# A change to a kernel

A Trainium2 kernel in raw Bass. Each change is traced through the code before it is run; then its result is given, and at the end why.

## The reference

~~~python
import numpy as np
import jax
import jax.numpy as jnp
def _softmax(x, axis=-1):
    return jax.nn.softmax(x, axis=axis)
def _gelu(x):
    return jax.nn.gelu(x, approximate=True)
def _silu(x):
    return jax.nn.silu(x)
def _sigmoid(x):
    return jax.nn.sigmoid(x)
def _layernorm(x, axis=-1, eps=1e-05):
    m = jnp.mean(x, axis=axis, keepdims=True)
    v = jnp.var(x, axis=axis, keepdims=True)
    return (x - m) / jnp.sqrt(v + eps)
def _scatter_add(tgt, idx, src, axis=0):
    return tgt.at[idx].add(src)
def _segment_sum(src, seg, n):
    return jax.ops.segment_sum(src, seg, n)
kernel_name = 'mk_adaln_d1_jaxref_r8_7c9596'
def setup_inputs(seed: int=0):
    np.random.seed(seed)
    _w = jnp.asarray
    def _L0_attn_setup():
        import jax, jax.numpy as jnp
        import numpy as np
        D_MODEL = 128
        N_HEADS = 16
        D_HEAD = D_MODEL // N_HEADS
        B, T = (2, 256)
        EPS = 1e-05
        key = jax.random.key(seed)
        ks = jax.random.split(key, 5)
        s = 1.0 / np.sqrt(D_MODEL)
        return {'x': jax.random.normal(ks[0], (B, T, D_MODEL), dtype=jnp.float32), 'W_q': jax.random.normal(ks[1], (D_MODEL, D_MODEL), dtype=jnp.float32) * s, 'W_k': jax.random.normal(ks[2], (D_MODEL, D_MODEL), dtype=jnp.float32) * s, 'W_v': jax.random.normal(ks[3], (D_MODEL, D_MODEL), dtype=jnp.float32) * s, 'W_o': jax.random.normal(ks[4], (D_MODEL, D_MODEL), dtype=jnp.float32) * s, 'gn_weight': jnp.ones((D_MODEL,), dtype=jnp.float32), 'gn_bias': jnp.zeros((D_MODEL,), dtype=jnp.float32)}
    _L0_attn_in = _L0_attn_setup()
    def _L0_ffn_setup():
        import jax, jax.numpy as jnp
        import numpy as np
        B, S, H = (8, 128, 128)
        FF = 512
        E = 8
        TOP_K = 2
        LN_EPS = 1e-12
        def _layernorm(x, w, b):
            mu = jnp.mean(x, axis=-1, keepdims=True)
            var = jnp.mean(jnp.square(x - mu), axis=-1, keepdims=True)
            return (x - mu) * jax.lax.rsqrt(var + LN_EPS) * w + b
        key = jax.random.key(seed)
        ks = jax.random.split(key, 8)
        sc_h = 1.0 / np.sqrt(H)
        sc_ff = 1.0 / np.sqrt(FF)
        return {'hidden_states': jax.random.normal(ks[0], (B, S, H), jnp.float32), 'router_w': jax.random.normal(ks[1], (E, H), jnp.float32) * sc_h, 'router_b': jnp.zeros((E,), jnp.float32), 'w1': jax.random.normal(ks[2], (E, FF, H), jnp.float32) * sc_h, 'b1': jax.random.normal(ks[3], (E, FF), jnp.float32) * 0.01, 'w2': jax.random.normal(ks[4], (E, H, FF), jnp.float32) * sc_ff, 'b2': jax.random.normal(ks[5], (E, H), jnp.float32) * 0.01, 'ln_w': jnp.ones((H,), jnp.float32), 'ln_b': jnp.zeros((H,), jnp.float32)}
    _L0_ffn_in = _L0_ffn_setup()
    _L0_c = _w((lambda *s: np.random.randn(*s).astype(np.float32) * 0.05)(4, 128))
    _L0_wmod = _w((lambda *s: np.random.randn(*s).astype(np.float32) * 0.05)(128, 6 * 128) * 128 ** (-0.5))
    _d = {'L0_attn_x': _L0_attn_in['x'], 'L0_attn_W_q': _L0_attn_in['W_q'], 'L0_attn_W_k': _L0_attn_in['W_k'], 'L0_attn_W_v': _L0_attn_in['W_v'], 'L0_attn_W_o': _L0_attn_in['W_o'], 'L0_attn_gn_weight': _L0_attn_in['gn_weight'], 'L0_attn_gn_bias': _L0_attn_in['gn_bias'], 'L0_ffn_router_w': _L0_ffn_in['router_w'], 'L0_ffn_router_b': _L0_ffn_in['router_b'], 'L0_ffn_w1': _L0_ffn_in['w1'], 'L0_ffn_b1': _L0_ffn_in['b1'], 'L0_ffn_w2': _L0_ffn_in['w2'], 'L0_ffn_b2': _L0_ffn_in['b2'], 'L0_ffn_ln_w': _L0_ffn_in['ln_w'], 'L0_ffn_ln_b': _L0_ffn_in['ln_b'], 'L0_c': _L0_c, 'L0_wmod': _L0_wmod}
    _x0 = _d['L0_attn_x']
    _d['L0_attn_x'] = jax.random.normal(jax.random.fold_in(jax.random.key(seed), 1), (4, 1024, 128), dtype=_x0.dtype)
    del _x0
    return _d
def reference(L0_attn_x, L0_attn_W_q, L0_attn_W_k, L0_attn_W_v, L0_attn_W_o, L0_attn_gn_weight, L0_attn_gn_bias, L0_ffn_router_w, L0_ffn_router_b, L0_ffn_w1, L0_ffn_b1, L0_ffn_w2, L0_ffn_b2, L0_ffn_ln_w, L0_ffn_ln_b, L0_c, L0_wmod):
    def _L0_attn_ref(x, W_q, W_k, W_v, W_o, gn_weight, gn_bias):
        import jax, jax.numpy as jnp
        import numpy as np
        D_MODEL = 128
        N_HEADS = 16
        D_HEAD = D_MODEL // N_HEADS
        B, T = (2, 256)
        EPS = 1e-05
        b, t, dm = x.shape
        h, dh = (N_HEADS, D_HEAD)
        gammas = 1.0 - 2.0 ** (-5.0 - jnp.arange(h, dtype=jnp.float32))
        q = (x @ W_q.T).reshape(b, t, h, dh)
        k = (x @ W_k.T).reshape(b, t, h, dh)
        v = (x @ W_v.T).reshape(b, t, h, dh)
        idx = jnp.arange(t)
        diff = idx[:, None] - idx[None, :]
        pow_ = jnp.maximum(diff, 0).astype(jnp.float32)
        decay = jnp.where(diff >= 0, gammas[:, None, None] ** pow_, 0.0)
        scale = jnp.sqrt(jnp.float32(dh))
        attn = jnp.einsum('bihd,bjhd->bhij', q, k) * decay[None] / scale
        y = jnp.einsum('bhij,bjhd->bihd', attn, v)
        mean = y.mean(axis=(1, 3), keepdims=True)
        var = y.var(axis=(1, 3), keepdims=True)
        yn = (y - mean) / jnp.sqrt(var + EPS)
        yn = yn.reshape(b, t, dm) * gn_weight + gn_bias
        return yn @ W_o.T
    def _L0_ffn_ref(hidden_states, router_w, router_b, w1, b1, w2, b2, ln_w, ln_b):
        import jax, jax.numpy as jnp
        import numpy as np
        B, S, H = (8, 128, 128)
        FF = 512
        E = 8
        TOP_K = 2
        LN_EPS = 1e-12
        def _layernorm(x, w, b):
            mu = jnp.mean(x, axis=-1, keepdims=True)
            var = jnp.mean(jnp.square(x - mu), axis=-1, keepdims=True)
            return (x - mu) * jax.lax.rsqrt(var + LN_EPS) * w + b
        b, s, h = hidden_states.shape
        flat = hidden_states.reshape(-1, h)
        logits = flat @ router_w.T + router_b
        topk_vals, topk_idx = jax.lax.top_k(logits, TOP_K)
        topk_w = jax.nn.softmax(topk_vals, axis=-1)
        out = jnp.zeros_like(flat)
        n_exp = w1.shape[0]
        for e in range(n_exp):
            cw = jnp.sum(jnp.where(topk_idx == e, topk_w, 0.0), axis=-1)
            y = jax.nn.gelu(flat @ w1[e].T + b1[e], approximate=False)
            y = y @ w2[e].T + b2[e]
            out = out + y * cw[:, None]
        out = out.reshape(b, s, h) + hidden_states
        return _layernorm(out, ln_w, ln_b)
    x = L0_attn_x
    mod = (_silu(L0_c) @ L0_wmod).reshape(L0_c.shape[0], 6, 1, -1)
    sa, ca, ga, sb, cb, gb = (mod[:, 0], mod[:, 1], mod[:, 2], mod[:, 3], mod[:, 4], mod[:, 5])
    ga = (2 * (ga >= 0) - 1) * jnp.maximum(jnp.abs(ga), 0.25)
    gb = (2 * (gb >= 0) - 1) * jnp.maximum(jnp.abs(gb), 0.25)
    h = _layernorm(x, axis=-1) * (1 + ca) + sa
    x = x + ga * _L0_attn_ref(h, L0_attn_W_q, L0_attn_W_k, L0_attn_W_v, L0_attn_W_o, L0_attn_gn_weight, L0_attn_gn_bias)
    h = _layernorm(x, axis=-1) * (1 + cb) + sb
    x = x + gb * _L0_ffn_ref(h, L0_ffn_router_w, L0_ffn_router_b, L0_ffn_w1, L0_ffn_b1, L0_ffn_w2, L0_ffn_b2, L0_ffn_ln_w, L0_ffn_ln_b)
    return x
_drawn_inputs = setup_inputs
def setup_inputs(seed=0):
    import zlib
    import numpy as np
    out = dict(_drawn_inputs(seed))
    spreads = {'L0_attn_gn_weight': (1.0, 0.2),
     'L0_attn_gn_bias': (0.0, 0.312),
     'L0_ffn_router_b': (0.0, 0.371),
     'L0_ffn_ln_w': (1.0, 0.2),
     'L0_ffn_ln_b': (0.0, 0.359)}
    factors = {'L0_ffn_b1': 49.789, 'L0_ffn_b2': 34.184}
    for name, (base, spread) in spreads.items():
        noise = np.random.default_rng([zlib.crc32(name.encode()), seed]).standard_normal(out[name].shape)
        drawn = base * np.exp(spread * noise) if base else spread * noise
        out[name] = jnp.asarray(drawn.astype(out[name].dtype))
    for name, factor in factors.items():
        out[name] = (out[name] * factor).astype(out[name].dtype)
    return out
~~~

## The kernel

This version passes the check below. Parts that the changes do not touch are left out, as marked.

~~~python
from contextlib import ExitStack
import numpy as np
import concourse.bass as bass
from concourse import mybir
F32 = mybir.dt.float32
I32 = mybir.dt.int32
ACT = mybir.ActivationFunctionType
ALU = mybir.AluOpType
AX = mybir.AxisListType
P = 128
HEADS = 16
DH = P // HEADS
BATCHES = 4
# ... lines 14 to 22 stand in the diff
TOKENS = TILES * P
TOP_K = 2
SLOTS = 256
NS = SLOTS // P
REGION = TOKENS + SLOTS
NOWHERE = 8 * TOKENS
ROW = P + 2
WIDE = 4
RING = 4
STEPS = TOP_K * TOKENS // SLOTS + EXPERTS - 1
ROUNDS = -(-STEPS // RING)
LAST_ROUND = STEPS - RING * (ROUNDS - 1)
EPS = 1e-5
# ... lines 36 to 58 stand in the diff
        "token": np.arange(P)[:, None] + P * np.arange(TILES)[None, :],
        "rank": np.tile(np.arange(EXPERTS, 0, -1.0)[None, :], (P, 1)),
        "decay": decay,
    }
    return {k: np.ascontiguousarray(v, np.float32) for k, v in tables.items()}
def plan_tables():
    e = np.arange(EXPERTS)
    tables = {
        "fill": np.tile(SLOTS * np.arange(TOKENS // SLOTS), EXPERTS),
        "upto": (e[None, :] <= e[:, None]).ravel(),
        "step": np.repeat(np.arange(STEPS), EXPERTS),
        "index": np.arange(STEPS),
        "start": REGION * e,
    }
    return {k: np.ascontiguousarray(v, np.float32) for k, v in tables.items()}
# ... lines 74 to 76 left out
def offsets(widths):
    at, out = 0, {}
    for name, n in widths:
        out[name] = (at, at + n)
        at += n
    return out, at
def build(nc, x, weights, consts, experts, plan, out):
# ... lines 84 to 88 left out
    with ExitStack() as ctx:
        def sb(name, cols, parts=P, dtype=F32):
            return ctx.enter_context(nc.sbuf_tensor(name, [parts, cols], dtype))
# ... lines 92 to 95 left out
        def const(name):
            return CONST[:, const_at[name][0]:const_at[name][1]]
        def wgt(name):
            return WGT[:, weight_at[name][0]:weight_at[name][1]]
        X = sb("X", TILES * P)
        YT = sb("YT", TILES * P)
        ROWS = [sb(f"ROWS_{k}", TILES * ROW) for k in range(TOP_K)]
        stat = sb("stat", TILES * 6)
        ystat = sb("ystat", TILES * 6)
        xstat = sb("xstat", TILES * 6)
        mean1, rstd1 = sb("mean1", TILES), sb("rstd1", TILES)
        mean2, rstd2 = sb("mean2", TILES), sb("rstd2", TILES)
        var = sb("var", TILES)
        half = sb("half", TILES)
        minus_half = sb("minus_half", TILES)
        silu = sb("silu", 3 * BATCHES)
        silu_bc = sb("silu_bc", BATCHES * P)
        shiftT, scaleT = sb("shiftT", TILES), sb("scaleT", TILES)
        MOD = sb("MOD", BATCHES * 4 * P)
        gate = sb("gate", 2 * BATCHES * P)
        WOG = sb("WOG", BATCHES * P)
# ... lines 117 to 119 left out
        h0 = [sb(f"h0_{p}", P) for p in range(2)]
        hT = [sb(f"hT_{p}", P) for p in range(2)]
        QK = [sb(f"QK_{p}", 2 * P) for p in range(2)]
        Qm = [sb(f"Qm_{p}", HEADS * P) for p in range(2)]
# ... lines 124 to 132 stand in the diff
        h2t = [sb(f"h2t_{g}", WIDE * P) for g in range(2)]
        BE = TPB * EXPERTS
        route = sb("route", 4 * BE)
        CHOSEN = sb("CHOSEN", BE)
        CHOSEN_BEFORE = sb("CHOSEN_BEFORE", EXPERTS)
        chosen_sum = sb("chosen_sum", EXPERTS)
        topv = sb("topv", 4 * TPB)
        slotf = sb("slotf", TOP_K * TPB)
        SLOT = sb("SLOT", TOP_K * TILES, dtype=I32)
# ... lines 142 to 147 left out
        IN = [sb(f"IN_{r}", NS * ROW) for r in range(RING)]
        EW = [sb(f"EW_{r}", EXPERT_COLS) for r in range(RING)]
        DEST = [sb(f"DEST_{p}", NS, dtype=I32) for p in range(2)]
        INT = [sb(f"INT_{p}", SLOTS) for p in range(2)]
# ... lines 152 to 158 stand in the diff
        BB, QB, KB, YB = bank[0], bank[1], bank[2], bank[3]
        TB = QB[:, 2 * P:3 * P]
        SC = bank[4:8]
        x_loaded = [sem(f"x_loaded{b}") for b in range(BATCHES)]
        decay_loaded, gm_read = sem("decay_loaded"), sem("gm_read")
        const_loaded, wgt_loaded = sem("const_loaded"), sem("wgt_loaded")
        dve_chain, act_step, pool_step, silu_ready = sem("dve_chain"), sem("act_step"), sem("pool_step"), sem("silu_ready")
        tick_done = sem("tick_done")
        var_ready, rstd_ready = sem("var_ready"), sem("rstd_ready")
        mod_ready, mod_read = sem("mod_ready"), sem("mod_read")
        h0_ready, h0T_ready, hT_ready = sem("h0_ready"), sem("h0T_ready"), sem("hT_ready")
        qk_ps, qk_ready, kv_ready, qm_ready = sem("qk_ps"), sem("qk_ready"), sem("kv_ready"), sem("qm_ready")
        qm2_ready = sem("qm2_ready")
        kvs_ready, qd_ready = sem("kvs_ready"), sem("qd_ready")
        sc_ready, p_ready = sem("sc_ready"), sem("p_ready")
        u_ready, um_ready, s_ready = sem("u_ready"), sem("um_ready"), sem("s_ready")
        y_ready, YT_ready = sem("y_ready"), sem("YT_ready")
# ... lines 176 to 194 left out
        fin_a, fin_b, fin_ready, stored = sem("fin_a"), sem("fin_b"), sem("fin_ready"), sem("stored")
        block = ctx.enter_context(nc.Block())
        def need(eng, s, value):
            if isinstance(value, int) and value <= 0:
# ... lines 199 to 211 stand in the diff
                if stage:
                    stages(stage, t)
        def stages(stage, t):
            if isinstance(t, int):
# ... lines 216 to 218 left out
        def expert_loop(eng, step):
            for r in range(RING):
                step(r, r)
            with eng.Fori(1, ROUNDS - 1) as turn:
# ... lines 223 to 226 left out
        def cols(tensor, t, n=P):
            return tensor[:, t * n:(t + 1) * n] if isinstance(t, int) else tensor[:, bass.ds(t * n, n)]
        def last_tile(t):
            return isinstance(t, int) and t == TILES - 1
        def near_end(t):
            return isinstance(t, int) and t >= TILES - 2
        @block.sync
        def _(sp):
# ... lines 235 to 261 left out
            sp.wait_ge(scattered, 16 * TOP_K * TILES)
# ... lines 263 to 265 left out
            back_v = returned.rearrange("(k g n p) d -> g p k n d", k=TOP_K, n=WIDE, p=P)
            out_v = out.rearrange("b (g n p) d -> (b g) p n d", n=WIDE, p=P)
            def load_back(g):
                need(sp, sum_a, g - 3)
                dst = BACK[g % 4].rearrange("p (k n d) -> p k n d", k=TOP_K, d=P)
                for k in range(TOP_K):
                    sp.dma_start(dst[:, k], back_v[g][:, k]).then_inc(back_loaded[g % 4], 16)
# ... lines 273 to 275 left out
            for g in range(TILES // WIDE):
                load_back(g)
            for g in range(TILES // WIDE):
                store(g)
            sp.wait_ge(stored, 16 * TILES // WIDE)
# ... lines 281 to 291 stand in the diff
            nc.gpsimd.memset(pad[:, :, P:ROW], float(NOWHERE)).then_inc(pool_step, 1)
            step = [0]
            def rsqrt(dst, src):
                step[0] += 1
                pool.wait_ge(var_ready, step[0])
                n = dst.shape[1]
                nc.gpsimd.tensor_tensor(dst, src, minus_half[:, 0:n], ALU.pow).then_inc(rstd_ready, 1)
            def rsqrt_tiles(dst, b):
                at = slice(b * TPB, (b + 1) * TPB)
                rsqrt(dst[:, at], var[:, at])
# ... lines 302 to 320 stand in the diff
                if s == 4:
                    rsqrt_tiles(rstd2, b)
                    pool.wait_ge(rstd_ready, BATCHES + 2 * b + 2)
                    at = slice(b * TPB, (b + 1) * TPB)
                    nc.gpsimd.tensor_tensor(mean2[:, at], mean2[:, at], rstd2[:, at], ALU.mult).then_inc(shift2_ready, 1)
                if s >= 11:
                    if s == 11:
                        pool.wait_ge(slot_ready, b + 1)
                        pool.wait_ge(row_ready, 2 * TOP_K * (b + 1))
                    for n in range((s - 11) * TPB // 4, (s - 10) * TPB // 4):
                        t = b * TPB + n
                        for k in range(TOP_K):
                            at = (b * TOP_K + k) * TPB + n
                            nc.gpsimd.indirect_dma_start(
                                dispatch, bass.IndirectOffsetOnAxis(SLOT[:, at:at + 1], 0),
# ... lines 336 to 338 left out
            phases_a_b(pool, a_step, b_stage, early)
            def send_back(i, r):
# ... lines 341 to 343 left out
                nc.gpsimd.tensor_tensor(tick[:, 0:1], tick[:, 1:2], tick[:, 1:2], ALU.add).then_inc(tick_done, 1)
                for n in range(NS):
                    nc.gpsimd.indirect_dma_start(
                        returned, bass.IndirectOffsetOnAxis(DEST[p][:, n:n + 1], 0),
                        RES[p][:, n * P:(n + 1) * P], None,
                        bounds_check=TOP_K * TOKENS - 1, oob_is_err=False).then_inc(sent_back[p], 16)
            expert_loop(pool, send_back)
            def add_residual(g):
                pool.wait_ge(fin_b, g + 1)
                nc.gpsimd.tensor_tensor(fin[g], fin[g], YT[:, g * WIDE * P:(g + 1) * WIDE * P], ALU.add)\
                    .then_inc(fin_ready, 1)
            for b in range(BATCHES):
                rsqrt_tiles(rstd1, b)
# ... lines 357 to 362 left out
        def _(act):
            act.wait_ge(wgt_loaded, 16)
            nc.scalar.activation(silu[:, 0:BATCHES], wgt("cT"), ACT.Exp, scale=-1.0).then_inc(act_step, 1)
            def front(u, p):
                need(act, h0T_ready, u + 1)
                need(act, kv_ready, u - 1)
                nc.scalar.activation(hT[p][:, :], TB[:, 0:P], ACT.Identity, bias=cols(shiftT, u, 1),
# ... lines 370 to 386 stand in the diff
                if isinstance(t, int):
                    stages(b_stage, t)
                if not near_end(t):
                    front(t + 2, p)
                y_back(t)
            def norm_y(g, b):
                act.wait_ge(gn_ready, b + 1)
                need(act, att_ready, g - 1)
                for n in range(WIDE):
                    last = nc.scalar.activation(yn[g % 2][:, n * P:(n + 1) * P], cols(YT, g * WIDE + n), ACT.Identity,
                                                bias=gsc[:, 4 * b:4 * b + 1], scale=gsc[:, 4 * b + 3:4 * b + 4])
                last.then_inc(yn_ready, 1)
            def normalise_x2(b, p):
                act.wait_ge(shift2_ready, b + 1)
                need(act, h2_ready, 2 * (b - 1) + p + 1)
                for n in range(WIDE):
                    t = b * TPB + p * WIDE + n
                    last = nc.scalar.activation(hn[p][:, n * P:(n + 1) * P], cols(X, t), ACT.Identity,
                                                bias=cols(mean2, t, 1), scale=cols(rstd2, t, 1))
                last.then_inc(n2_ready, 1)
            def h2_back(g, p):
                act.wait_ge(h2T_ready, g + 1)
                need(act, lg_ready, g // 2)
                nc.scalar.activation(h2t[p][:, :], BB[:, :], ACT.Copy).then_inc(h2t_ready, 1)
                for k in range(TOP_K):
                    dst = ROWS[k][:, g * WIDE * ROW:(g + 1) * WIDE * ROW].rearrange("p (n d) -> p n d", d=ROW)
# ... lines 413 to 449 left out
            for b in range(BATCHES):
                act.wait_ge(shift_ready, b + 1)
                for g in (2 * b, 2 * b + 1):
                    for n in range(WIDE):
                        t = g * WIDE + n
                        last = nc.scalar.activation(fin[g][:, n * P:(n + 1) * P], ROWS[0][:, t * ROW:t * ROW + P],
                                                    ACT.Identity, bias=cols(mean1, t, 1), scale=cols(rstd1, t, 1))
                    last.then_inc(fin_a, 1)
        @block.tensor
        def _(pe):
            mm = nc.tensor.matmul
            pe.wait_ge(wgt_loaded, 16)
            pe.wait_ge(silu_ready, 1)
            for n in range(2):
                mm(BB[:, n * BATCHES:(n + 1) * BATCHES], wgt("wmod")[:, n * P:(n + 1) * P],
                   silu[:, 2 * BATCHES:3 * BATCHES], start=True, stop=True, skip_group_check=True)\
                    .then_inc(mod_ready, 1)
            for b in range(BATCHES):
                mm(SC[b][:, :], cols(silu_bc, b), wgt("wmod")[:, 2 * P:6 * P],
                   start=True, stop=True).then_inc(mod_ready, 1)
            def transpose_in(u, p):
                need(pe, h0_ready, u + 1)
# ... lines 472 to 522 stand in the diff
                pe.wait_ge(yn_ready, g + 1)
                if p == 0:
                    need(pe, rank_read, b)
                else:
                    pe.wait_ge(x2_ready, g)
                for n in range(WIDE):
                    last = mm(BB[:, n * P:(n + 1) * P], yn[p][:, n * P:(n + 1) * P], cols(WOG, b), start=True,
                              stop=True, skip_group_check=True)
                last.then_inc(att_ready, 1)
            def h2_transpose(b, p):
# ... lines 533 to 538 left out
                for n in range(WIDE):
                    at = slice(n * P, (n + 1) * P)
                    last = nc.tensor.transpose(BB[:, at], h2[p][:, at], const("ident"))
                last.then_inc(h2T_ready, 1)
            def b_stage(b, s):
# ... lines 544 to 552 left out
                if s == 8:
                    pe.wait_ge(h2t_ready, 2 * b + 2)
                    for t in range(TPB):
                        at = t % WIDE * P
                        last = mm(BB[:, t * EXPERTS:(t + 1) * EXPERTS], h2t[t // WIDE][:, at:at + P], wgt("rwT"),
                                  start=True, stop=True, skip_group_check=True)
                    last.then_inc(lg_ready, 1)
                if s == 10:
# ... lines 561 to 563 left out
                    mm(BB[:, 0:BE], const("before"), CHOSEN[:, :], start=True, stop=False, skip_group_check=True)
                    tiles = lambda ap, n: ap.unsqueeze(1).broadcast_to((P, n, EXPERTS))
                    for n in range(TPB - 1):
                        mm(BB[:, (n + 1) * EXPERTS:BE], const("ones"),
                           tiles(CHOSEN[:, n * EXPERTS:(n + 1) * EXPERTS], TPB - 1 - n), start=False, stop=False,
                           skip_group_check=True)
                    last = mm(BB[:, 0:BE], const("ones"), tiles(CHOSEN_BEFORE[:, :], TPB), start=False, stop=True,
                              skip_group_check=True)
                    last.then_inc(rank_ready, 1)
# ... lines 573 to 582 stand in the diff
            pe.wait_ge(total_ready, BATCHES)
            mm(bank[6][:, 0:EXPERTS], const("ones"), CHOSEN_BEFORE[:, :], start=True, stop=True)\
                .then_inc(count_ready, 1)
            pe.wait_ge(plan_ready, 3)
            def transpose_rows(r):
                for n in range(NS):
                    last = nc.tensor.transpose(bank[4 + r % 2][:, n * P:(n + 1) * P], IN[r][:, n * ROW:n * ROW + P],
                                               const("ident"))
                last.then_inc(inT_ps, 1)
            def expert_step(i, r):
                p = r % 2
                for f in range(FC):
# ... lines 595 to 597 left out
                    mm(bank[f][:, 0:SLOTS], EW[r][:, f * P:(f + 1) * P], INT[p][:, :], start=True, stop=True)\
                        .then_inc(hid_ps, 1)
            def second_layer(i, r):
                p = r % 2
                need(pe, res_ready, i - 1)
                for n in range(NS):
                    for f in range(FC):
                        if n == 0:
                            need(pe, hid_ready, i * FC + f + 1)
                        last = mm(bank[6 + p][:, n * P:(n + 1) * P], HID[f][:, n * P:(n + 1) * P],
                                  EW[r][:, FF + f * P:FF + (f + 1) * P], start=(f == 0), stop=(f == FC - 1),
                                  skip_group_check=True)
                last.then_inc(moe_ready, 1)
# ... lines 611 to 630 left out
        def _(dve):
# ... lines 632 to 637 left out
            def moments(stats, mean, variance, tmp, eps, sign=1.0):
# ... lines 639 to 645 left out
                v.scalar_tensor_tensor(out=variance, in0=tmp, scalar=0.25, in1=variance, op0=ALU.mult,
                                       op1=ALU.add).then_inc(var_ready, 1)
# ... lines 648 to 653 left out
            v.tensor_copy(silu_bc[:, :].rearrange("p (b m) -> p b m", b=BATCHES),
                          silu[:, 2 * BATCHES:3 * BATCHES].unsqueeze(2).broadcast_to((P, BATCHES, P)))\
             .then_inc(silu_ready, 1)
            def first_stats(b):
                dve.wait_ge(x_loaded[b], 16)
                for t in range(b * TPB, (b + 1) * TPB):
                    last = v.bn_stats(cols(stat, t, 6), cols(X, t))
                link(last)
                at = slice(b * TPB, (b + 1) * TPB)
                moments(stat[:, b * TPB * 6:(b + 1) * TPB * 6], mean1[:, at], var[:, at], half[:, at], EPS)
            first_stats(0)
# ... lines 665 to 667 left out
            v.tensor_scalar(scaleT[:, :].rearrange("p (b t) -> p b t", b=BATCHES), per_batch(ca), 1.0, None,
                            ALU.add).then_inc(mod_read, 1)
            mod = MOD[:, :].rearrange("p (b k d) -> p b k d", b=BATCHES, k=4)
            three = lambda tensor: tensor[:, 0:BATCHES * P].rearrange("p (b d) -> p b d", b=BATCHES)
            spread = lambda ap: ap.unsqueeze(1).broadcast_to((P, BATCHES, P))
            def clamp_gate(k):
                g = mod[:, :, k, :]
                hi = gate[:, BATCHES * P:].rearrange("p (b d) -> p b d", b=BATCHES)
                link(v.scalar_tensor_tensor(out=hi, in0=g, scalar=-1.0, in1=g, op0=ALU.mult, op1=ALU.max))
                link(v.tensor_scalar(hi, hi, 0.25, None, ALU.max))
# ... lines 678 to 686 stand in the diff
                    link(v.tensor_tensor(three(WOG), three(gate), spread(wgt("woT")), ALU.mult))
                    link(v.tensor_scalar(mod[:, :, 2, :], mod[:, :, 2, :], 1.0, None, ALU.add))
                    for k in range(TOP_K):
                        dst = ROWS[k][:, :].rearrange("p (t d) -> p t d", d=ROW)[:, :, P]
                        link(v.tensor_scalar(dst, const("token"), float(k * TOKENS), None, ALU.add))
                    dve.wait_ge(rstd_ready, BATCHES)
            def normalise(u, p):
                need(dve, h0T_ready, u - 1)
                v.tensor_scalar(h0[p][:, :], cols(X, u), cols(mean1, u, 1), cols(rstd1, u, 1), ALU.subtract,
                                ALU.mult).then_inc(h0_ready, 1)
# ... lines 697 to 733 stand in the diff
                    y_stats(TILES - 1)
                dve.wait_ge(ystat_ready, (b + 1) * TPB)
                ys = ystat[:, b * TPB * 6:(b + 1) * TPB * 6].rearrange("p (n s) -> p n s", s=3)
# ... lines 737 to 739 left out
                v.tensor_reduce(mean_c, mu, AX.X, ALU.add)
                link(v.tensor_tensor(sq, mu, mu, ALU.mult))
                v.tensor_scalar(mean_c, mean_c, 1.0 / (2 * TPB), None, ALU.mult)
                link(v.scalar_tensor_tensor(out=sq, in0=sq, scalar=P / 2.0, in1=m2, op0=ALU.mult, op1=ALU.add))
                link(v.tensor_reduce(square_c, sq, AX.X, ALU.add))
                v.tensor_scalar(square_c, square_c, 1.0 / SEQ, None, ALU.mult).then_inc(gmean_ready, 1)
            mean_h, square_h, var_h, rstd_h = [lambda b, n=n: gsc[:, 4 * b + n:4 * b + n + 1] for n in range(4)]
            def head_variance(b):
# ... lines 748 to 752 left out
                v.tensor_scalar(var_h(b), var_h(b), EPS, None, ALU.add).then_inc(var_ready, 1)
            def norm_affine(b):
                dve.wait_ge(rstd_ready, BATCHES + 2 * b + 1)
                link(v.tensor_scalar(rstd_h(b), rstd_h(b), wgt("gn_w"), None, ALU.mult))
                link(v.tensor_tensor(mean_h(b), mean_h(b), rstd_h(b), ALU.mult))
                v.tensor_scalar(mean_h(b), mean_h(b), -1.0, wgt("gn_b"), ALU.mult, ALU.add).then_inc(gn_ready, 1)
            def residual(b, p):
# ... lines 760 to 762 left out
                v.tensor_tensor(x4, BB[:, :], x4, ALU.add).then_inc(x2_ready, 1)
                dve.wait_ge(x2_ready, g + 1)
                for n in range(WIDE):
                    t = g * WIDE + n
                    last = v.bn_stats(cols(xstat, t, 6), cols(X, t))
                if p == 1:
                    link(last)
                    at = slice(b * TPB, (b + 1) * TPB)
# ... lines 771 to 794 left out
            def first_choice(b):
                dve.wait_ge(lg_ready, b + 1)
                v.tensor_tensor(te(0), BB[:, 0:BE].rearrange("p (t e) -> p t e", e=EXPERTS), over(wgt("r_b")),
                                ALU.add).then_inc(lg_read, 1)
# ... lines 799 to 808 left out
            def weights_and_slots(b):
# ... lines 810 to 812 left out
                v.tensor_tensor(te(0), BB[:, 0:BE].rearrange("p (t e) -> p t e", e=EXPERTS),
                                over(const("region")), ALU.add).then_inc(rank_read, 1)
                dve.wait_ge(exp_out, b + 1)
                link(v.tensor_scalar(per_tile(2), per_tile(3), 1.0, None, ALU.add))
# ... lines 817 to 820 left out
                v.tensor_reduce(slotf[:, 0:TPB], te(1), AX.X, ALU.add)
                v.tensor_reduce(slotf[:, TPB:], te(3), AX.X, ALU.add)
                link(v.tensor_tensor(weight[1], weight[0], per_tile(3), ALU.mult))
                v.tensor_copy(SLOT[:, b * TOP_K * TPB:(b + 1) * TOP_K * TPB], slotf[:, :]).then_inc(slot_ready, 1)
                link(v.tensor_reduce(chosen_sum[:, :], CHOSEN[:, :].rearrange("p (t e) -> p e t", e=EXPERTS), AX.X,
                                     ALU.add))
                v.tensor_tensor(CHOSEN_BEFORE[:, :], CHOSEN_BEFORE[:, :], chosen_sum[:, :], ALU.add)\
                 .then_inc(total_ready, 1)
            def b_stage(b, s):
# ... lines 830 to 832 left out
                    work[s](b)
                if s in (3, 4):
                    residual(b, s - 3)
# ... lines 836 to 842 stand in the diff
                dve.wait_ge(mod_ready, 3 + b)
                v.tensor_copy(MOD[:, b * 4 * P:(b + 1) * 4 * P], SC[b][:, :]).then_inc(mod_read, 1)
            keys_values(0, 0)
            dve.wait_ge(decay_loaded, 16)
            phases_a_b(dve, step, b_stage, early)
            dve.wait_ge(count_ready, 1)
            dve.wait_ge(plan_loaded, 16)
            at, work = 0, {}
            for name, n in [("count", EXPERTS), ("steps", EXPERTS), ("upto", EXPERTS), ("end", EXPERTS),
                            ("past", STEPS * EXPERTS), ("spent", STEPS * EXPERTS), ("expert", STEPS),
                            ("start", STEPS), ("used", STEPS), ("skip", STEPS), ("begun", EXPERTS * (TOKENS // SLOTS))]:
                work[name] = plan_w[:, at:at + n]
                at += n
            table = lambda name: PLAN[:, plan_at[name][0]:plan_at[name][1]]
            pairs = lambda ap, n: ap.rearrange("p (a b) -> p a b", b=n)
            per_row = lambda ap, n: ap.unsqueeze(2).broadcast_to((1, ap.shape[1], n))
            per_col = lambda ap, n: ap.unsqueeze(1).broadcast_to((1, n, ap.shape[1]))
            FS = TOKENS // SLOTS
            link(v.tensor_copy(work["count"], bank[6][0:1, 0:EXPERTS]))
            link(v.tensor_tensor(work["end"], work["count"], table("start"), ALU.add))
# ... lines 863 to 865 left out
            link(v.tensor_reduce(work["steps"], pairs(work["begun"], FS), AX.X, ALU.add))
# ... lines 867 to 894 left out
            def take_dest(i, r):
# ... lines 896 to 905 left out
                for n in range(NS):
                    w = n * ROW + P + 1
                    last = v.tensor_scalar(RES[p][:, n * P:(n + 1) * P], RES[p][:, n * P:(n + 1) * P],
                                           IN[r][:, w:w + 1], None, ALU.mult)
                last.then_inc(res_ready, 1)
# ... lines 911 to 919 left out
            def add_results(g):
                dve.wait_ge(back_loaded[g % 4], 16 * TOP_K * (g // 4 + 1))
                back, rows = BACK[g % 4], ROWS[0][:, g * WIDE * ROW:(g + 1) * WIDE * ROW]
                rows = rows.rearrange("p (n d) -> p n d", d=ROW)[:, :, 0:P]
                half_of = WIDE * P
                h = four(hn[g % 2][:, :])
                v.tensor_tensor(h, four(back[:, 0:half_of]), four(back[:, half_of:]), ALU.add).then_inc(sum_a, 1)
                dve.wait_ge(sum_a, g + 1)
                v.tensor_tensor(rows, h, rows, ALU.add).then_inc(sum_b, 1)
                dve.wait_ge(sum_b, g + 1)
                for n in range(WIDE):
                    t = g * WIDE + n
                    last = v.bn_stats(cols(fstat, t, 6), ROWS[0][:, t * ROW:t * ROW + P])
                return last
            def last_moments(b):
                at = slice(b * TPB, (b + 1) * TPB)
                moments(fstat[:, b * TPB * 6:(b + 1) * TPB * 6], mean1[:, at], var[:, at], half[:, at], EPS_FFN)
            def shift(b):
                at = slice(b * TPB, (b + 1) * TPB)
                dve.wait_ge(rstd_ready, 3 * BATCHES + b + 1)
                v.scalar_tensor_tensor(out=mean1[:, at], in0=mean1[:, at], scalar=-1.0, in1=rstd1[:, at],
                                       op0=ALU.mult, op1=ALU.mult).then_inc(shift_ready, 1)
            def scale(b):
                for g in (2 * b, 2 * b + 1):
                    dve.wait_ge(fin_a, g + 1)
                    v.tensor_tensor(four(fin[g]), four(fin[g]), all4(cols(LNW, b)), ALU.mult).then_inc(fin_b, 1)
# ... lines 946 to 955 left out
def kernel(**inputs):
# ... lines 957 to 960 left out
    def rows(name):
        return np.tile(arr(name)[None, :], (P, 1))
# ... lines 963 to 988 left out
~~~

## The check

Each version is built for the chip and then run in the instruction-level simulator with its race detector on. The run must end, and the outputs must be finite and agree with the reference within bounds. A version can fail by a data race, a semaphore race, a deadlock, NaN or inf, wrong values, a read of memory that it has not written, or a refusal by the build. The simulator fills memory that was never written with NaN and refuses most reads of bytes that still belong to an earlier tile.

## Change 1, to the kernel above

~~~diff
--- before.py
+++ after.py
@@ -14,9 +14,13 @@
 SEQ = 1024
 TILES = BATCHES * SEQ // P
 TPB = SEQ // P
+C = 64
+CPT = P // C
 GROUPS = 4
 HPG = HEADS // GROUPS
-LANE = 32 + DH
+HALF = HEADS // 2
+POOL_HEADS = 10
+LANE = 64 + DH
 EXPERTS = 8
 FF = 512
 FC = FF // P
@@ -36,23 +40,24 @@
 EPS_FFN = 1e-12
 STAGES = 15
 AB_STEPS = TILES + STAGES
-EARLY = 4
+PEELED = 2
 def shape_constants():
     gamma = 1.0 - 2.0 ** (-5.0 - np.arange(HEADS, dtype=np.float64))
     head = np.arange(P) // DH
-    j, i = np.arange(P)[:, None], np.arange(P)[None, :]
+    j, i = np.arange(C)[:, None], np.arange(C)[None, :]
     decay = np.where(i >= j, gamma[:, None, None] ** np.maximum(i - j, 0), 0.0) / np.sqrt(DH)
-    decay = decay.transpose(1, 0, 2).reshape(P, HEADS * P)
-    last = np.arange(TILES) % TPB == TPB - 1
+    decay = np.tile(decay.transpose(1, 0, 2).reshape(C, HEADS * C), (CPT, 1))
+    qdec = np.tile(gamma[head][:, None] ** (i + 1) / np.sqrt(DH), (1, CPT))
+    chunk = np.arange(TILES * CPT)
     tables = {
         "ident": np.eye(P),
         "same_head": (head[:, None] == head[None, :]),
         "head_mean": (head[:, None] == head[None, :]) / DH,
-        "qdec": gamma[head][:, None] ** (i + 1) / np.sqrt(DH),
-        "kdec": gamma[head][None, :] ** (P - 1 - j),
+        "qdec": qdec,
+        "qdec_first": np.where(np.arange(P)[None, :] < C, 0.0, qdec),
+        "kdec": np.tile(gamma[head][None, :] ** (C - 1 - j), (CPT, 1)),
         "of_head": (head[:, None] == np.arange(HEADS)[None, :]),
-        "carry": np.where(last[None, :], 0.0, gamma[head][:, None] ** P),
-        "keep": np.tile(1.0 - last[None, :], (P, 1)),
+        "carry": np.where(chunk[None, :] % (TPB * CPT) == 0, 0.0, gamma[head][:, None] ** C),
         "before": (np.arange(P)[:, None] < np.arange(P)[None, :]),
         "ones": np.ones((P, P)),
         "region": np.tile(REGION * np.arange(EXPERTS)[None, :], (P, 1)),
@@ -124,9 +129,9 @@
         Qd = [sb(f"Qd_{p}", P) for p in range(2)]
         V = [sb(f"V_{p}", GROUPS * HPG * LANE) for p in range(2)]
         Kd = [sb(f"Kd_{p}", P) for p in range(2)]
-        PR = [sb(f"PR_{p}", HEADS * P) for p in range(2)]
-        UM = sb("UM", P)
-        STATE = [sb(f"STATE_{p}", P) for p in range(2)]
+        PR = [sb(f"PR_{p}", HEADS * C) for p in range(2)]
+        UM = sb("UM", CPT * P)
+        STATE = [sb(f"STATE_{n}", GROUPS * 64) for n in range(2 * CPT)]
         yn = [sb(f"yn_{g}", WIDE * P) for g in range(2)]
         hn = [sb(f"hn_{g}", WIDE * P) for g in range(2)]
         h2 = [sb(f"h2_{g}", WIDE * P) for g in range(2)]
@@ -152,7 +157,7 @@
         HID = [sb(f"HID_{f}", SLOTS) for f in range(FC)]
         RES = [sb(f"RES_{p}", SLOTS) for p in range(2)]
         tick = sb("tick", 2)
-        BACK = [PR[r // 2][:, r % 2 * TOP_K * WIDE * P:(r % 2 + 1) * TOP_K * WIDE * P] for r in range(4)]
+        BACK = [buffer[:, 0:TOP_K * WIDE * P] for buffer in PR + V]
         fin = [Qm[g // 4][:, g % 4 * WIDE * P:(g % 4 + 1) * WIDE * P] for g in range(TILES // WIDE)]
         fstat = sb("fstat", TILES * 6)
         bank = [ctx.enter_context(nc.psum_tensor(f"bank{n}", [P, 512], F32)) for n in range(8)]
@@ -199,13 +204,17 @@
                 return
             eng.wait_ge(s, value)
         def phases_a_b(eng, step, stage, early=None):
-            for t in range(EARLY):
+            def peeled(t, n):
                 step(t, t % 2)
                 if early:
-                    early(t)
-            with eng.Fori(EARLY // 2, TPB // 2) as pair:
+                    early(n)
+            for t in range(PEELED):
+                peeled(t, t)
+            with eng.Fori(PEELED // 2, (TPB - PEELED) // 2) as pair:
                 step(2 * pair, 0)
                 step(2 * pair + 1, 1)
+            for t in range(TPB - PEELED, TPB):
+                peeled(t, t - TPB + 2 * PEELED)
             for t in range(TPB, AB_STEPS):
                 if t < TILES:
                     step(t, t % 2)
@@ -281,11 +290,12 @@
         @block.gpsimd
         def _(pool):
             nc.gpsimd.memset(minus_half[:, :], -0.5).then_inc(pool_step, 1)
-            nc.gpsimd.memset(STATE[0][:, :], 0.0).then_inc(pool_step, 1)
+            for n in range(2 * CPT):
+                nc.gpsimd.memset(STATE[n][:, :], 0.0).then_inc(pool_step, 1)
             nc.gpsimd.memset(CHOSEN_BEFORE[:, :], 0.0).then_inc(pool_step, 1)
             nc.gpsimd.memset(tick[:, :], 0.0).then_inc(pool_step, 1)
             nc.gpsimd.memset(PADDING[:, :], 0.0).then_inc(pool_step, 1)
-            pool.wait_ge(pool_step, 5)
+            pool.wait_ge(pool_step, 8)
             for p in range(2):
                 nc.gpsimd.memset(V[p][:, :], 0.0).then_inc(pool_step, 1)
             pad = PADDING[:, :].rearrange("p (n d) -> p n d", d=ROW)
@@ -302,19 +312,21 @@
             rsqrt_tiles(rstd1, 0)
             def queries(u, p):
                 need(pool, qk_ready, u + 1)
-                need(pool, sc_ready, GROUPS * (u - 1))
-                nc.gpsimd.tensor_tensor(Qm[p][:, 0:HEADS // 2 * P].rearrange("p (h i) -> p h i", i=P),
-                                        QK[p][:, 0:P].unsqueeze(1).broadcast_to((P, HEADS // 2, P)),
-                                        const("of_head")[:, 0:HEADS // 2].unsqueeze(2)
-                                        .broadcast_to((P, HEADS // 2, P)), ALU.mult).then_inc(qm_ready, 1)
+                need(pool, sc_ready, 2 * (u - 1))
+                nc.gpsimd.tensor_tensor(Qm[p][:, 0:POOL_HEADS * P].rearrange("p (h i) -> p h i", i=P),
+                                        QK[p][:, 0:P].unsqueeze(1).broadcast_to((P, POOL_HEADS, P)),
+                                        const("of_head")[:, 0:POOL_HEADS].unsqueeze(2)
+                                        .broadcast_to((P, POOL_HEADS, P)), ALU.mult).then_inc(qm_ready, 1)
                 need(pool, y_ready, u - 1)
-                nc.gpsimd.tensor_tensor(Qd[p][:, :], QK[p][:, 0:P], const("qdec"), ALU.mult).then_inc(qd_ready, 1)
+                first = isinstance(u, int) and u % TPB == 0
+                nc.gpsimd.tensor_tensor(Qd[p][:, :], QK[p][:, 0:P], const("qdec_first" if first else "qdec"),
+                                        ALU.mult).then_inc(qd_ready, 1)
             def a_step(t, p):
                 if not last_tile(t):
                     queries(t + 1, 1 - p)
-            def early(t):
-                if t + 1 < BATCHES:
-                    rsqrt_tiles(rstd1, t + 1)
+            def early(n):
+                if n + 1 < BATCHES:
+                    rsqrt_tiles(rstd1, n + 1)
             def b_stage(b, s):
                 if s == 1:
                     rsqrt(gsc[:, 4 * b + 3:4 * b + 4], gsc[:, 4 * b + 2:4 * b + 3])
@@ -370,17 +382,22 @@
                                      scale=cols(scaleT, u, 1)).then_inc(hT_ready, 1)
             def queries_keys(u, p):
                 need(act, qk_ps, u + 1)
-                need(act, sc_ready, GROUPS * (u - 1))
+                need(act, sc_ready, 2 * (u - 1))
                 need(act, qd_ready, u - 1)
                 nc.scalar.activation(QK[p][:, :], QB[:, 0:2 * P], ACT.Copy).then_inc(qk_ready, 1)
                 need(act, qk_ready, u + 1)
-                for h in range(HEADS // 2, HEADS):
+                for h in range(POOL_HEADS, HEADS):
                     last = nc.scalar.activation(Qm[p][:, h * P:(h + 1) * P], QK[p][:, 0:P], ACT.Copy,
                                                 scale=const("of_head")[:, h:h + 1])
                 last.then_inc(qm2_ready, 1)
             def y_back(t):
                 need(act, y_ready, t + 1)
-                nc.scalar.activation(cols(YT, t), YB[:, 0:P], ACT.Copy).then_inc(YT_ready, 1)
+                for g in range(GROUPS):
+                    for c in range(CPT):
+                        src = YB[64 * (g % 2) + 32 * c:64 * (g % 2) + 32 * (c + 1), g // 2 * C:(g // 2 + 1) * C]
+                        dst = cols(YT[32 * g:32 * (g + 1), :], 2 * t + c, C)
+                        last = nc.scalar.activation(dst, src, ACT.Copy)
+                last.then_inc(YT_ready, 1)
             def step(t, p):
                 if not last_tile(t):
                     queries_keys(t + 1, 1 - p)
@@ -472,51 +489,67 @@
                 need(pe, hT_ready, u)
                 need(pe, qk_ready, u)
                 nc.tensor.transpose(TB, h0[p][:, :], const("ident")).then_inc(h0T_ready, 1)
-            def project(u, p):
+            def project_qk(u, p):
                 need(pe, hT_ready, u + 1)
                 need(pe, qk_ready, u)
                 mm(QB[:, 0:P], wgt("wqT"), hT[p][:, :], start=True, stop=True)
                 mm(QB[:, P:2 * P], wgt("wkT"), hT[p][:, :], start=True, stop=True, skip_group_check=True)\
                     .then_inc(qk_ps, 1)
+            def project_kv(u, p):
                 need(pe, kvs_ready, u)
-                need(pe, um_ready, u - 1)
+                need(pe, um_ready, u)
                 mm(KB[:, 0:2 * P], hT[p][:, :], WGT[:, weight_at["wvT"][0]:weight_at["wkT2"][1]],
                    start=True, stop=True, skip_group_check=True).then_inc(kv_ready, 1)
             def scores(t, p):
                 need(pe, qm_ready, t + 1)
-                for g in range(GROUPS):
-                    if g == GROUPS // 2:
+                q = Qm[p][:, :].rearrange("p (h i) -> p h i", i=P)
+                for s in range(2):
+                    if s == 1:
                         need(pe, qm2_ready, t + 1)
-                    need(pe, p_ready, GROUPS * (t - 1) + g + 1)
-                    mm(SC[g][:, :], QK[p][:, P:2 * P], Qm[p][:, g * HPG * P:(g + 1) * HPG * P], start=True,
-                       stop=True).then_inc(sc_ready, 1)
+                    need(pe, p_ready, 2 * (t - 2) + s + 1)
+                    for c in range(CPT):
+                        at = slice(c * C, (c + 1) * C)
+                        last = mm(SC[2 * p + s][at, :], QK[p][:, P + c * C:P + (c + 1) * C],
+                                  q[:, s * HALF:(s + 1) * HALF, at], start=True, stop=True)
+                    last.then_inc(sc_ready, 1)
             def state_update(t, p):
-                need(pe, kvs_ready, min(t + 2, TILES) if isinstance(t, int) else t + 2)
+                need(pe, kvs_ready, t + 1)
                 need(pe, um_ready, t)
-                values = V[p][:, :].rearrange("p (h c) -> p h c", c=LANE)[:, :, 0:DH]
-                mm(KB[:, 2 * P:3 * P], Kd[p][:, :], values, start=True, stop=True, skip_group_check=True)\
-                    .then_inc(u_ready, 1)
+                values = V[p][:, :].rearrange("p (h c) -> p h c", c=LANE)
+                for c in range(CPT):
+                    last = mm(KB[:, (2 + c) * P:(3 + c) * P], Kd[p][:, :], values[:, :, 32 * c:32 * c + DH],
+                              start=True, stop=True, skip_group_check=True)
+                last.then_inc(u_ready, 1)
             def outputs(t, p):
                 need(pe, YT_ready, t)
                 need(pe, qd_ready, t + 1)
-                need(pe, s_ready, t)
-                mm(YB[:, 0:P], STATE[p][:, :], Qd[p][:, :], start=True, stop=False, skip_group_check=True)
-                need(pe, p_ready, GROUPS * (t + 1))
-                for a in range(HPG):
-                    for g in range(GROUPS):
-                        at, h = g * HPG * LANE + 32 * a, g * HPG + a
-                        last = mm(YB[32 * g:32 * (g + 1), 0:P], V[p][:, at:at + 32], PR[p][:, h * P:(h + 1) * P],
-                                  start=False, stop=(a == HPG - 1), skip_group_check=True)
+                need(pe, s_ready, 2 * t + 1)
+                out_at = lambda g: (slice(64 * (g % 2), 64 * (g % 2 + 1)), slice(g // 2 * C, (g // 2 + 1) * C))
+                for s in range(2):
+                    for c in range(CPT):
+                        for g in (2 * s, 2 * s + 1):
+                            rows, at = out_at(g)
+                            mm(YB[rows, at], STATE[2 * p + c][:, 64 * g:64 * (g + 1)], Qd[p][:, c * C:(c + 1) * C],
+                               start=(c == 0), stop=False, skip_group_check=True)
+                    need(pe, p_ready, 2 * t + s + 1)
+                    for a in range(HPG):
+                        for g in (2 * s, 2 * s + 1):
+                            rows, at = out_at(g)
+                            col, h = g * HPG * LANE + 64 * a, g * HPG + a
+                            last = mm(YB[rows, at], V[p][:, col:col + 64], PR[p][:, h * C:(h + 1) * C],
+                                      start=False, stop=(a == HPG - 1), skip_group_check=True)
                 last.then_inc(y_ready, 1)
             def step(t, p):
                 if not last_tile(t):
-                    project(t + 1, 1 - p)
+                    project_qk(t + 1, 1 - p)
+                state_update(t, p)
                 scores(t, p)
+                if not last_tile(t):
+                    project_kv(t + 1, 1 - p)
                 if not near_end(t):
                     transpose_in(t + 2, p)
                 if isinstance(t, int):
                     stages(b_stage, t)
-                state_update(t, p)
                 outputs(t, p)
             def attend(b, p):
                 g = 2 * b + p
@@ -573,10 +606,11 @@
             pe.wait_ge(const_loaded, 16)
             pe.wait_ge(mod_read, 2)
             transpose_in(0, 0)
-            project(0, 0)
+            project_qk(0, 0)
+            project_kv(0, 0)
             transpose_in(1, 1)
             pe.wait_ge(mod_read, 2 + BATCHES)
-            pe.wait_ge(pool_step, 8)
+            pe.wait_ge(pool_step, 11)
             phases_a_b(pe, step, None)
             for t in range(TILES, AB_STEPS):
                 stages(b_stage, t)
@@ -678,9 +712,11 @@
                 link(v.tensor_scalar(three(gate), g, 0.0, 2.0, ALU.is_ge, ALU.mult))
                 link(v.scalar_tensor_tensor(out=gate[:, 0:BATCHES * P], in0=gate[:, 0:BATCHES * P], scalar=-1.0,
                                             in1=gate[:, BATCHES * P:], op0=ALU.add, op1=ALU.mult))
-            def early(t):
-                if t + 1 < BATCHES:
-                    first_stats(t + 1)
+            def early(n):
+                if n + 1 < BATCHES:
+                    first_stats(n + 1)
+                    if n == 1:
+                        dve.wait_ge(rstd_ready, 2)
                 else:
                     dve.wait_ge(mod_read, 2 + BATCHES)
                     clamp_gate(0)
@@ -697,37 +733,49 @@
             def keys_values(u, p):
                 need(dve, y_ready, u - 1)
                 need(dve, kv_ready, u + 1)
-                v.tensor_copy(V[p][:, :].rearrange("p (h c) -> p h c", c=LANE)[:, :, 0:DH],
-                              KB[:, 0:P].rearrange("p (h d) -> p h d", d=DH))
+                for c in range(CPT):
+                    rows = slice(c * C, (c + 1) * C)
+                    v.tensor_copy(V[p][rows, :].rearrange("p (h c) -> p h c", c=LANE)[:, :, 32 * c:32 * c + DH],
+                                  KB[rows, 0:P].rearrange("p (h d) -> p h d", d=DH))
                 v.tensor_tensor(Kd[p][:, :], KB[:, P:2 * P], const("kdec"), ALU.mult).then_inc(kvs_ready, 1)
             def mask(t, p):
-                for g in range(GROUPS):
-                    need(dve, sc_ready, GROUPS * t + g + 1)
-                    if g == 0:
+                for s in range(2):
+                    need(dve, sc_ready, 2 * t + s + 1)
+                    if s == 0:
                         need(dve, y_ready, t - 1)
-                    at = slice(g * HPG * P, (g + 1) * HPG * P)
-                    v.tensor_tensor(PR[p][:, at], SC[g][:, :], const("decay")[:, at], ALU.mult).then_inc(p_ready, 1)
+                    at = slice(s * HALF * C, (s + 1) * HALF * C)
+                    v.tensor_tensor(PR[p][:, at], SC[2 * p + s][:, :], const("decay")[:, at], ALU.mult)\
+                     .then_inc(p_ready, 1)
             def state(t, p):
                 need(dve, u_ready, t + 1)
-                need(dve, s_ready, t)
-                v.scalar_tensor_tensor(out=UM[:, :], in0=KB[:, 2 * P:3 * P], scalar=cols(const("keep"), t, 1),
-                                       in1=const("same_head"), op0=ALU.mult, op1=ALU.mult).then_inc(um_ready, 1)
-                need(dve, um_ready, t + 1)
-                need(dve, y_ready, t)
-                v.scalar_tensor_tensor(out=STATE[1 - p][:, :], in0=STATE[p][:, :], scalar=cols(const("carry"), t, 1),
-                                       in1=UM[:, :], op0=ALU.mult, op1=ALU.add).then_inc(s_ready, 1)
+                need(dve, s_ready, 2 * t)
+                v.tensor_tensor(UM[:, :].rearrange("p (c d) -> p c d", c=CPT),
+                                KB[:, 2 * P:4 * P].rearrange("p (c d) -> p c d", c=CPT),
+                                const("same_head").unsqueeze(1).broadcast_to((P, CPT, P)), ALU.mult)\
+                 .then_inc(um_ready, 1)
+                for c in range(CPT):
+                    if c == 0:
+                        need(dve, um_ready, t + 1)
+                        need(dve, y_ready, t)
+                    else:
+                        need(dve, s_ready, 2 * t + 1)
+                    view = lambda n: STATE[n][:, :].rearrange("p (g d) -> p g d", d=64)[:, :, 32 * (n % 2):32 * (n % 2 + 1)]
+                    v.scalar_tensor_tensor(out=view((2 * p + c + 1) % 4), in0=view(2 * p + c),
+                                           scalar=cols(const("carry"), 2 * t + c, 1),
+                                           in1=UM[:, c * P:(c + 1) * P].rearrange("p (g d) -> p g d", d=32),
+                                           op0=ALU.mult, op1=ALU.add).then_inc(s_ready, 1)
             def y_stats(t):
                 v.bn_stats(cols(ystat, t, 6), cols(YT, t)).then_inc(ystat_ready, 1)
             def step(t, p):
+                if not near_end(t):
+                    normalise(t + 2, p)
+                state(t, p)
+                need(dve, YT_ready, t)
+                mask(t, p)
                 if not last_tile(t):
                     keys_values(t + 1, 1 - p)
-                if not near_end(t):
-                    normalise(t + 2, p)
-                need(dve, YT_ready, t)
-                mask(t, p)
                 if not (isinstance(t, int) and t == 0):
                     y_stats(t - 1)
-                state(t, p)
             def head_moments(b):
                 if b == BATCHES - 1:
                     dve.wait_ge(YT_ready, TILES)
@@ -836,7 +884,7 @@
                 if s in (5, 6):
                     hidden(b, s - 5)
             dve.wait_ge(rstd_ready, 1)
-            dve.wait_ge(pool_step, 8)
+            dve.wait_ge(pool_step, 11)
             normalise(0, 0)
             normalise(1, 1)
             for b in range(BATCHES):
~~~

### Trace

1. Inventory, in diff order.
- Constants: `C=64`, `CPT=2`, `HALF=8`, `POOL_HEADS=10`, `LANE=72`, `PEELED=2`.
- Tables: `decay` becomes 128x1024, `qdec_first` is new, `kdec` and `carry` go per chunk, `keep` goes.
- Buffers: `PR` 1024 columns, `UM` 256, four `STATE` of 256, `BACK` over `PR + V`.
- `phases_a_b`: peels t=0,1,6,7.
- Pool: more memsets, `pool_step` 8 and 11, `sc_ready` counts, ten heads, `qdec_first`.
- ACT: six heads, eight copies out of `YB`.
- PE: split projection, `scores` on banks 4 to 7, `state_update` on KB 256:512, `outputs` in 64-row blocks.
- DVE: `early`, `keys_values`, `mask`, `state`, and a new order in `step`.

2. Space. Per partition: PR -8192 bytes, V +4096, UM +512, STATE 1024 to 4096 (+3072), constants about -3584. The sum shrinks. `BACK` needs 1024 columns; PR has 1024 and V has 16*72=1152.

3. Loop. The old `Fori(2, 4)` ran t=4..7, so the bounds are start and end. The new one is `Fori(1, 3)`, t=2..5, then 6 and 7 with n = 2 and 3. Does a batch start fall inside the loop? Pool asks for u=t+1, 3..6 there; u=8 comes at t=7 as an int, so `u % TPB == 0` is seen. The initial `queries(0, 0)` is in left-out lines.

4. Early work. DVE runs `first_stats(1)`, `(2)`, `(3)` after t=0, 1, 6; Pool runs the matching `rsqrt_tiles`, with var_ready steps 2, 3, 4. `normalise(8)` runs at t=6 and needs rstd1 of batch 1: `dve.wait_ge(rstd_ready, 2)` at n==1 covers it. `normalise(16)` at t=14 comes after the wait for BATCHES at n==3. Gates and `WOG` are made after t=7, before the first batch's stages on DVE.

5. `pool_step`: 1 + 4 + 1 + 1 + 1 = 8, then V twice = 10, pad = 11. The waits of PE and DVE say 11. Does another engine read `PADDING` on an old count of 8? Its reader is in left-out lines. The printed lines give no early DMA of it; `REGION = TOKENS + SLOTS` suggests rows added after the counts, which would follow DVE's wait for 11. This stays a residual risk.

6. V layout. Head a of a group has data at 72a + 32c; the window of `outputs` is 64a..64a+64. For a=3, data sits at 216 and 248 in window 192..256, giving rows 24 and 56 = 8a + 32c. For a=1: 72 and 104 in 64..128, rows 8 and 40. No neighbour enters. Key rows of chunk c fill only the 32c lane; the other lane holds the memset zero. So output row 32c+8a+d sums chunk c only.

7. Scores. `SC[2*p+s][at, :]` has 64 rows and 8*64=512 columns, one bank. Keys of chunk c meet queries of chunk c. The two `start=True` writes are in separate quadrants. Reuse at t waits `p_ready` 2(t-2)+s+1, which is the mask of the same bank two tiles back. Heads 0..7 come from Pool; 8, 9 from Pool and 10..15 from ACT, and s=1 waits on both. The first use of the banks follows `mod_read` 2+BATCHES.

8. YB flags. For s=0, c=0 starts rows 0:64 and 64:128 at columns 0:64. At s=1 `start` on columns 64:128 clears bits over the whole bank and those quadrants. Does that damage the first half? Its sums are complete by then, and the Trainium skill's PSUM page says only bits are cleared, not data. Within a half, c=1 accumulates with the idle 32 state columns zero. Closed.

9. State. At t, c=0 writes STATE[2p+1] from STATE[2p], c=1 writes STATE[(2p+2)%4]. `outputs(t)` needs both 2p (s_ready 2t) and 2p+1 (s_ready 2t+1); it waits 2t+1. The overwrite of the other tile's STATE by c=1 follows `y_ready` t, i.e. outputs(t-1). STATE[2p] is next overwritten in state(t+1), behind y_ready t+1. UM reuse waits s_ready 2t; c=1 waits 2t+1. Reset: at t=8, Qd of chunk 16 is zero through `qdec_first`, and carry[16]=0 drops the old state after it. At t=31 the last state is harmless.

10. KB is one bank with four users. `state_update(t)` waits kvs_ready t+1 (the V and Kd reader has finished) and um_ready t. `project_kv(t+1)` waits um_ready t+1, so the UM read of columns 256:512 is over. DVE reads for keys_values(t+1) wait kv_ready t+2, and the next PE write waits kvs_ready t+2. No PE write meets a DVE read. V[p] and Kd[p] are rewritten after y_ready u-1, which also follows the earlier state_update on PE.

11. QK, Qm and hT. Two sc_ready per tile: `2*(u-1)` means scores(u-2) done, right for parity reuse. `front(u)` waits kv_ready u-1, and project_kv is the last reader of hT[p]. QB is rewritten after qk_ready and hT_ready as before.

12. Does the new order form a cycle? At t, PE does project_qk(t+1), state_update, scores, project_kv(t+1) waiting for state(t), transpose, stages, outputs. DVE does normalise, state(t) needing u_ready t+1 and y_ready t, then mask, then keys_values(t+1) needing project_kv(t+1). At t=0: kvs_ready 1 comes from `keys_values(0, 0)`, u_ready 1, um_ready 1, project_kv(1), s_ready 1, p_ready 2, outputs(0). A middle trip t=4 needs outputs(3), which rests on mask(3). ACT's front(t+2) comes before y_back(t), and PE's next project_qk needs that front. At t=31 projections are skipped. No cycle; DVE now depends on PE only ahead of the PE stages.

13. `y_back`: rows 64(g%2)+32c, columns (g//2)*64 go to YT rows 32g, columns (2t+c)*64. g=3, c=1: 96:128, 64:128 to rows 96:128. All eight areas are distinct, and ACT's queue is strict FIFO, so the last increment covers them. YB is rewritten only after YT_ready t. Every start is a multiple of 32; the Trainium skill does not forbid different input and output partitions.

14. Values. qdec gamma^(i+1), kdec gamma^(63-j), carry gamma^64, decay gamma^(i-j), one 1/sqrt(DH) on each output path: the recurrence is exact. `BACK` over V is loaded after the expert results, long after the last outputs.

15. Forecast: the riskiest new access is DVE's read of KB 256:512 beside `project_kv` in the same bank, closed by `need(pe, um_ready, u)`. The remaining risk lies in left-out lines, such as the reader of `PADDING`. A pass is expected.

Verdict before the run: it passes the check (chance of passing: 84 in 100).

### Result

The version passed the check.

## Why change 1 passed

A near version gave wrong values:

~~~text
output 0 (4, 1024, 128): relative error 1.041e-01 (under 2e-2 is asked for); farthest at (3, 931, 42): 1.6787434816360474 for 0.5896353125572205
~~~

From that version to this one:

~~~diff
--- before.py
+++ after.py
@@ -526,17 +526,17 @@
                 need(pe, s_ready, 2 * t + 1)
                 out_at = lambda g: (slice(64 * (g % 2), 64 * (g % 2 + 1)), slice(g // 2 * C, (g // 2 + 1) * C))
-                for c in range(CPT):
-                    for g in range(GROUPS):
-                        rows, at = out_at(g)
-                        mm(YB[rows, at], STATE[2 * p + c][:, 64 * g:64 * (g + 1)], Qd[p][:, c * C:(c + 1) * C],
-                           start=(c == 0), stop=False, skip_group_check=True)
-                for a in range(HPG):
-                    for g in range(GROUPS):
-                        if a == 0 and g % 2 == 0:
-                            need(pe, p_ready, 2 * t + g // 2 + 1)
-                        rows, at = out_at(g)
-                        col, h = g * HPG * LANE + 64 * a, g * HPG + a
-                        last = mm(YB[rows, at], V[p][:, col:col + 64], PR[p][:, h * C:(h + 1) * C],
-                                  start=False, stop=(a == HPG - 1), skip_group_check=True)
+                for s in range(2):
+                    for c in range(CPT):
+                        for g in (2 * s, 2 * s + 1):
+                            rows, at = out_at(g)
+                            mm(YB[rows, at], STATE[2 * p + c][:, 64 * g:64 * (g + 1)], Qd[p][:, c * C:(c + 1) * C],
+                               start=(c == 0), stop=False, skip_group_check=True)
+                    need(pe, p_ready, 2 * t + s + 1)
+                    for a in range(HPG):
+                        for g in (2 * s, 2 * s + 1):
+                            rows, at = out_at(g)
+                            col, h = g * HPG * LANE + 64 * a, g * HPG + a
+                            last = mm(YB[rows, at], V[p][:, col:col + 64], PR[p][:, h * C:(h + 1) * C],
+                                      start=False, stop=(a == HPG - 1), skip_group_check=True)
                 last.then_inc(y_ready, 1)
             def step(t, p):
~~~

`YB` packs two head-group halves into one PSUM bank. By `out_at`, groups 0 and 2 share rows 0:64, and groups 1 and 3 share rows 64:128, in columns 0:64 and 64:128. The deciding rule is the Trainium skill's PSUM page: `start=True` clears the written-bits of the whole bank over the quadrants written, and a later write without it overwrites where the bit is clear.

The passing version runs `for s in range(2)` outermost. Groups 0 and 1 get both state products and all four `PR` products before groups 2 and 3 start, so the late clear touches bits of finished sums only.

The near version ran c=0 for all four groups first. The starts of groups 2 and 3 cleared the bits of groups 0 and 1, so their c=1 state product, with `start=False`, overwrote the c=0 product. In rows 0:32 of each block the c=1 `STATE` columns are zero, so heads 0 to 7 lost the carried state for the first 64 tokens of each tile; the `PR` products were then added normally. That fits finite values and the error of 1.041e-01. The message names no instruction, but the matmul order is what differs. The PSUM page says the chip would likewise give wrong numbers without an error; not run.

The trace in hindsight. Step 8 decided it: it asked whether the `start` of s=1 damages the first half and closed it because "Its sums are complete by then".

Step 12 is false in "DVE now depends on PE only ahead of the PE stages". `state` also waits `y_ready` t from `outputs(t-1)`, and `first_choice` waits `lg_ready`, which PE's `b_stage` raises at s == 8. Its no-cycle finding is borne out by the run that ended.

Step 5 left the reader of `PADDING` open on left-out lines; the pass settles that for the simulator. Step 14's "long after the last outputs" for `BACK` over `V` also rested on left-out waits.

To carry over. When matmul groups share a PSUM bank and quadrants, list every `start=True` in issue order and check that no other group there still has an accumulating write to come, even where the columns are disjoint.
